# A change to a kernel

A Trainium2 kernel in raw Bass. Each change is traced through the code before it is run; then its result is given, and at the end why.

## The inputs

From the reference program:

~~~python
kernel_name = 'mk_vit_tower_d1_tok_img768_r4_a7be16'
~~~

The reference program's inputs, by name, type and shape:

~~~text
x: float32 [64, 3, 224, 224]
L0_tok_ln1_g: float32 [768]
L0_tok_ln1_b: float32 [768]
L0_tok_W: float32 [768, 192]
L0_tok_b: float32 [192]
L0_tok_ln2_g: float32 [192]
L0_tok_ln2_b: float32 [192]
L0_attn_w_qkv: float32 [576, 192]
L0_attn_b_qkv: float32 [576]
L0_attn_w_proj: float32 [192, 192]
L0_attn_b_proj: float32 [192]
L0_ffn_ln1_g: float32 [192]
L0_ffn_ln1_b: float32 [192]
L0_ffn_in_w: float32 [576, 192]
L0_ffn_in_b: float32 [576]
L0_ffn_out_w: float32 [192, 192]
L0_ffn_out_b: float32 [192]
L0_ffn_mlp_w1: float32 [192, 768]
L0_ffn_mlp_b1: float32 [768]
L0_ffn_mlp_w2: float32 [768, 192]
L0_ffn_mlp_b2: float32 [192]
L0_ffn_ln2_g: float32 [192]
L0_ffn_ln2_b: float32 [192]
L0_ffn_gate_w: float32 [4, 192]
L0_ffn_gate_b: float32 [4]
L0_ffn_exp_w1: float32 [4, 192, 768]
L0_ffn_exp_b1: float32 [4, 768]
L0_ffn_exp_w2: float32 [4, 768, 192]
L0_ffn_exp_b2: float32 [4, 192]
~~~

## The kernel

This version passes the check below. Parts that the changes do not touch are left out, as marked.

~~~python
import itertools
from contextlib import ExitStack
import concourse.bass as bass
from concourse import mybir
ALU = mybir.AluOpType
ACT = mybir.ActivationFunctionType
AX = mybir.AxisListType
F32 = mybir.dt.float32
F16 = mybir.dt.float16
EPS = 1e-5
WSCALE = 16.0
RSQRT_OPS = 2
COUNT_NAMES = itertools.count()
def wait(eng, sem, value):
    if not isinstance(value, int) or value > 0:
        eng.wait_ge(sem, value)
# ... lines 17 to 23 left out
        for sem, value in counts:
# ... lines 25 to 29 left out
        for sem, value in known:
            wait(eng, sem, value)
def attention_phase(nc, block, layers, patch_args, heads=12):
    n_tok, dim = layers[0][0].shape
    name = "a"
    NL = len(layers)
# ... lines 36 to 39 left out
    NU = NL * UL
# ... lines 41 to 43 left out
    tail = dim - 128
# ... lines 45 to 60 left out
        return nc.dram_tensor(f"{name}_{label}", shape, dt, kind="Internal").ap()
    qk_scr = scratch("qk", (2, 2, 3, dim, unit_t), F16)
    inv_scr = scratch("recip", (SUMS, half_t), F32)
    with ExitStack() as ctx:
        def sb(label, shape, dt):
            return ctx.enter_context(nc.sbuf_tensor(f"{name}_{label}", shape, dt))
        def ps(label, shape, dt=F32):
            return ctx.enter_context(nc.psum_tensor(f"{name}_{label}", shape, dt))
        def sem(label):
            return ctx.enter_context(nc.semaphore(f"{name}_{label}"))
# ... lines 71 to 76 left out
        ident = sb("ident", [128, 128], F32)
        lo_mask = sb("lo_mask", [128, 1], F32)
# ... lines 79 to 84 left out
        wf = sb("wf", [128, 2, 3 * dim], F32)
        wh = [sb(f"wh{i}", [128, 2, 3 * dim], F16) for i in range(NL)]
        wl = [sb(f"wl{i}", [128, 2, 3 * dim], F16) for i in range(NL)]
# ... lines 88 to 96 left out
        gcol = sb("gcol", [128, 2], F32)
        bcol = sb("bcol", [128, 2], F32)
# ... lines 99 to 101 left out
        mv = sb("mv", [half_t, 4, 2], F32)
# ... lines 103 to 118 left out
        w_in = [sem(f"w_in{i}") for i in range(NL)]
# ... lines 120 to 131 left out
        xn_s = sem("xn_s")
# ... lines 133 to 173 left out
        USES = {
# ... lines 175 to 178 left out
        def last_reader(use, step):
            order = [u for u in USES if BANK[u] == BANK[use]]
            for back in range(1, 4 * len(order)):
                at = order.index(use) - back
                _, kind, s, per_unit, this = USES[order[at % len(order)]]
# ... lines 184 to 394 left out
        def gpsimd_program(pool, patches):
# ... lines 396 to 437 left out
            def scale_tokens(u, b, layer):
                at, var = scale_ops(u, layer), mv[:, :, 1]
                scale, shift = scales[b], shifts[b]
# ... lines 441 to 459 left out
            def norm_tokens(u, b, layer):
                at, n, scale, shift = scale_ops(u, layer), 1 + layer, scales[b], shifts[b]
# ... lines 462 to 495 left out
        def scalar_program(act, patches):
# ... lines 497 to 618 left out
            def high_rows(u, b, m, layer):
                for which in range(2):
                    wait(act, scr_s[which], 64 * (u - 1))
                wait(act, qk_s, QB * u + m + 1)
                act.activation(qkh[b][:, m, :], misc[BANK[f"QK{m}"]][:, 0:unit_t], ACT.Identity,
                               bias=bq16[layer][:, m:m + 1]).then_inc(qh_s, 1)
# ... lines 625 to 647 left out
        def vector_program(dve, patches):
# ... lines 649 to 820 left out
            def low_rows(u, b, m, layer):
                for which in range(2):
                    wait(dve, scr_s[which], 64 * (u - 1))
                wait(dve, qh_s, QB * u + m + 1)
                dve.scalar_tensor_tensor(out=qkl[b][:, m, :], in0=misc[BANK[f"QK{m}"]][:, 0:unit_t],
                                         scalar=bq16[layer][:, m:m + 1], in1=qkh[b][:, m, :],
                                         op0=ALU.add, op1=ALU.subtract).then_inc(ql_s, 1)
# ... lines 828 to 838 left out
        def tensor_program(pe, patches):
# ... lines 840 to 852 left out
            def bias_products():
                pe.wait_ge(w_f[1], W_READY[1])
                for m in range(QB):
                    cs = slice(m * 128, (m + 1) * 128)
# ... lines 857 to 999 left out
            def rows(bank, u, b, m, layer):
                wait(pe, xl_s, 2 * (u + 1))
                cs = slice(m * 128, (m + 1) * 128)
# ... lines 1003 to 1015 left out
            def turn_rows(bank, u, part):
                if part == 0:
                    wait(pe, xn_s, NORM * u + 4)
                else:
                    wait(pe, xn_s, NORM * (u + 1))
                for t in range(4):
                    at = bank[:, t * half_t:(t + 1) * half_t]
                    if part == 0:
                        ins = pe.transpose(at, xn[:, t, 0:128], ident[0:half_t, 0:half_t])
                    else:
                        ins = pe.transpose(at, xn[:, t, 128:256], ident[0:half_t, 0:half_t])
                ins.then_inc(xt_s, 1)
# ... lines 1028 to 1090 left out
        ins = pe.matmul(out, lhs, rhs, start=(i == 0), stop=(i == len(terms) - 1))
    return ins
def tokenize_phase(nc, outer, block, img, dst, ln1_g, ln1_b, w, bias, ln2_g, ln2_b, told,
# ... lines 1094 to 1099 left out
    R = G_IMG * G_ROWS
# ... lines 1101 to 1104 left out
    feats, dim = w.shape
    KT = feats // 128
    line = patch * side
    UPG = cols // 2
    NU = n_groups * UPG
    half = feats // 2
    assert n_img % G_IMG == 0 and KT % 2 == 0
    with ExitStack() as ctx:
        def sb(label, shape, dt):
            return ctx.enter_context(nc.sbuf_tensor(f"t_{label}", shape, dt))
        def ps(label, shape, dt=F32):
            return ctx.enter_context(nc.psum_tensor(f"t_{label}", shape, dt))
        def sem(label):
            return outer.enter_context(nc.semaphore(f"t_{label}"))
        rows = [nc.alloc_sbuf_tensor_at("t_rows0", [R, chans, line], F32, offset=told["rows0"]), sb("rows1", [R, chans, line], F32)]
        ident = sb("ident", [128, 128], F32)
        ones = sb("ones", [128, R], F32)
        wraw = sb("wraw", [128, KT, dim], F32)
        wf = sb("wf", [128, KT, dim], F32)
        wh = sb("wh", [128, KT, dim], F16)
        wl = sb("wl", [128, KT, dim], F16)
        gcol = sb("gcol", [128, KT], F32)
        bcol = sb("bcol", [128, KT], F32)
        g16 = sb("g16", [128, KT], F32)
# ... lines 1129 to 1138 left out
        mv = [sb(f"mv{i}", [R, 4, 2], F32) for i in range(2)]
        rstd = [sb(f"rstd{i}", [R, 4], F32) for i in range(3)]
# ... lines 1141 to 1152 left out
        consts, w_in, col_in, row_in, w_ok, bp_s = sem("consts"), sem("w_in"), sem("col_in"), sem("row_in"), sem("w_ok"), sem("bp_s")
        rows_in = [sem(f"rows_in{i}") for i in range(2)]
        st_s, mv_s, norm_s = sem("st_s"), sem("mv_s"), sem("norm_s")
        xn_s, tr_s, xh_s, xl_s = sem("xn_s"), sem("tr_s"), sem("xh_s"), sem("xl_s")
# ... lines 1157 to 1207 left out
        def _(pool):
# ... lines 1209 to 1224 left out
            def step(s, kinds):
# ... lines 1226 to 1231 left out
                if "A" in kinds or "C" in kinds:
                    at = NORM * (s - FIRST)
                    cs = slice(0 if "A" in kinds else 2, 4 if "C" in kinds else 2)
# ... lines 1235 to 1250 left out
        def _(act):
# ... lines 1252 to 1266 left out
            def step(s, kinds):
                if "B" in kinds:
# ... lines 1269 to 1271 left out
                    for t in range(2):
                        wait(act, norm_s, NORM * (u + 1))
                        wait(act, tr_s, 2 * (u - 1) + t + 1)
                        act.activation(xn[t][:].rearrange("r (a x) -> r a x", x=patch), patches(rows[gb], 2 * v + t), ACT.Identity,
                                       scale=rstd[u % 3][:, t:t + 1], bias=shift[u % 3][:, t:t + 1]).then_inc(xn_s, 1)
# ... lines 1277 to 1282 left out
            def normalise(u, b):
                wait(act, norm_s, NORM * (u - FIRST + 1))
                wait(act, out_s[u % YN], 16 * (u // YN))
                for t in range(2):
                    act.activation(yn[u % YN][:, t, :], yp[b][0:R, t * dim:(t + 1) * dim], ACT.Identity,
                                   scale=rstd[u % 3][:, 2 + t:3 + t], bias=shift[u % 3][:, 2 + t:3 + t]).then_inc(yn_s, 1)
# ... lines 1289 to 1344 left out
        def _(pe):
# ... lines 1346 to 1352 left out
            def step(s, kinds):
# ... lines 1354 to 1362 left out
                if "C" in kinds:
                    u, b = s, s % 2
                    for t in range(2):
# ... lines 1366 to 1368 left out
                        ins = products(pe, yp[b][0:R, t * dim:(t + 1) * dim],
                                       [(x[b][t][:, k, :], m[:, k, :]) for k in range(KT) for x, m in ((xh, wh), (xh, wl), (xl, wh))]
# ... lines 1371 to 1373 left out
def ffn_phase(nc, x3, h1, out, mlp, experts, ln_g, ln_b, gate_w, gate_b):
    n_tok, dim = x3.shape
    hid = mlp[0].shape[1]
    n_exp = experts[0].shape[0]
    NF = n_exp + 1
    P = 128
    T = 2 * P
    NU = n_tok // T
    CH = hid // P
    tail = dim - P
    MLP = n_exp
    LAYERS = [n_exp, 0, 1, 2, 3]
# ... lines 1386 to 1392 stand in the diff
    first_unit = [sum(sizes[:b]) for b in range(len(sizes))]
    NB = len(sizes)
    assert sum(sizes) == NU and n_exp == 4 and n_tok % T == 0 and CH == 6
    assert all(u % RING + n <= RING for u, n in zip(first_unit, sizes))
# ... lines 1397 to 1399 left out
    w1s = [experts[0][e] for e in range(n_exp)] + [mlp[0]]
    w2s = [experts[2][e] for e in range(n_exp)] + [mlp[2]]
# ... lines 1402 to 1408 stand in the diff
        def sem(label):
            return ctx.enter_context(nc.semaphore(f"f_{label}"))
        ident = sb("ident", [P, P], F32)
        lo_mask = sb("lo_mask", [P, 1], F32)
        row_mask = sb("row_mask", [P, 1], F32)
        ones = sb("ones", [P, P], F16)
        before = sb("before", [P, P], F16)
        w1f = [sb(f"w1f{i}", [P, 2, hid], F32) for i in range(2)]
        w2f = [sb(f"w2f{i}", [P, CH, dim], F32) for i in range(2)]
        w1h = sb("w1h", [P, NF, 2, hid], F16)
        w1l = sb("w1l", [P, NF, 2, hid], F16)
        w2h = sb("w2h", [P, NF, CH, dim], F16)
        w2l = sb("w2l", [P, NF, CH, dim], F16)
        b1c = sb("b1c", [P, NF, CH], F32)
        b2f = sb("b2f", [P, NF, dim], F32)
        b2h = sb("b2h", [P, NF, dim], F16)
        b2r = sb("b2r", [P, NF, dim], F16)
# ... lines 1426 to 1430 left out
        gcol = sb("gcol", [P, 2], F32)
        bcol = sb("bcol", [P, 2], F32)
# ... lines 1433 to 1439 stand in the diff
        place = sb("place", [P, T], F32)
        id_col = sb("id_col", [P, 4], F16)
        tile_no = sb("tile_no", [P, NT], F32)
# ... lines 1443 to 1447 left out
        x4 = [sb(f"x4_{i}", [P, 2, dim], F32) for i in range(3)]
        acc = [sb(f"acc{i}", [P, 2, dim], F32) for i in range(3)]
        stats = sb("stats", [P, 2, 6], F32)
# ... lines 1451 to 1457 stand in the diff
        hl = [sb(f"hl{i}", [P, CH, T], F16) for i in range(2)]
        lg = sb("lg", [P, BMAX, n_exp], F32)
# ... lines 1460 to 1470 left out
        idxf = sb("idxf", [P, BMAX, 2], F32)
        free_no = sb("free_no", [P, 4, n_exp], F32)
# ... lines 1473 to 1479 stand in the diff
        pad_at = sb("pad_at", [P, n_exp], I32)
# ... lines 1481 to 1485 left out
        past = sb("past", [P, n_exp, NT], F32)
        expert_f = sb("expert_f", [P, NT], F32)
# ... lines 1488 to 1503 stand in the diff
        small_in = sem("small_in")
        b1_in = sem("b1_in")
        w_sc = sem("w_sc")
        w_hi = sem("w_hi")
        w_lo = sem("w_lo")
# ... lines 1509 to 1525 left out
        xn_s = sem("xn_s")
        tm_s = sem("tm_s")
# ... lines 1528 to 1535 left out
        sc_s = [sem(f"sc_s{i}") for i in range(4)]
# ... lines 1537 to 1541 left out
        mine_s = sem("mine_s")
# ... lines 1543 to 1552 stand in the diff
        ehl_s = sem("ehl_s")
# ... lines 1554 to 1557 left out
        XN, PRE, POST = 3, 11, 6
# ... lines 1559 to 1564 left out
        W_DMAS = 4
        n_small = 2 * NF - 1 + 2 + 2 * 3
        N_CONST = 27
        def prep_step(n):
            return 3 * n
        @block.sync
        def _(sp):
            def load_weights(n):
# ... lines 1573 to 1578 stand in the diff
                sp.dma_start(w2f[n % 2][:], w2s[f].rearrange("(c p) e -> p c e", p=P)).then_inc(w_in[n % 2], 16)
# ... lines 1580 to 1588 left out
            for f in [MLP, *range(n_exp)]:
                sp.dma_start(b1c[:, f, :], b1s[f].rearrange("(c p) -> p c", p=P), allow_slow_non_contiguous=True).then_inc(b1_in if f == MLP else small_in, 16)
            load_unit(1)
            sp.wait_ge(consts, 4)
            for f in range(NF):
                sp.dma_start(b2f[0:2, f, :], b2s[f].partition_broadcast(2)).then_inc(small_in, 16)
            sp.dma_start(graw[:], gate_w).then_inc(small_in, 16)
            sp.dma_start(gb[:], gate_b.partition_broadcast(P)).then_inc(small_in, 16)
            for col, vec in ((gcol, ln_g), (bcol, ln_b)):
                v = vec.rearrange("(p o) -> p o", o=1)
                sp.dma_start(col[:, 0:1], v[0:P]).then_inc(small_in, 16)
                for part in range(2):
                    sp.dma_start(col[part * tail:(part + 1) * tail, 1:2], v[P:dim]).then_inc(small_in, 16)
            load_weights(1)
# ... lines 1603 to 1609 stand in the diff
                sp.dma_start(o_rows[:, 2 * u:2 * u + 2, :], acc[u % 3][:]).then_inc(out_s, 16)
            for s in range(NU + 2):
                if s + 2 < NU:
                    load_unit(s + 2)
                for n in range(2, NF):
                    if s == prep_step(n) - 2:
                        load_weights(n)
                if s >= 2:
                    store(s - 2)
# ... lines 1619 to 1625 stand in the diff
                sp.wait_ge(sc_s[j], 16 * NU)
# ... lines 1627 to 1635 stand in the diff
        def _(pool):
            pool.memset(ident[:], 0.0).then_inc(consts, 1)
            pool.memset(lo_mask[:], -1.0).then_inc(consts, 1)
            pool.wait_ge(consts, 2)
            pool.affine_select(out=ident[:], in_=ident[:], compare_op=ALU.not_equal, fill=1.0, base=0,
                               pattern=[[-1, P]], channel_multiplier=1).then_inc(consts, 1)
            pool.memset(lo_mask[0:64, :], 0.0).then_inc(first_s, 1)
# ... lines 1643 to 1652 left out
            pool.memset(zrows[:], 0.0).then_inc(consts, 1)
            pool.memset(zero16[:], 0.0).then_inc(consts, 1)
            pool.memset(xr[:], 0.0).then_inc(consts, 1)
            pool.memset(padrows[:], 0.0).then_inc(consts, 1)
# ... lines 1657 to 1666 left out
            pool.iota(zrows[:, :, ID], pattern=[[P, 2]], base=0, channel_multiplier=1, allow_small_or_imprecise_dtypes=True).then_inc(consts, 1)
            pool.iota(choice[:], pattern=[[1, 2], [0, n_exp]], base=0, channel_multiplier=0, allow_small_or_imprecise_dtypes=True).then_inc(consts, 1)
            pool.iota(region[:], pattern=[[CAP, n_exp]], base=0, channel_multiplier=0, allow_small_or_imprecise_dtypes=True).then_inc(consts, 1)
            pool.iota(expert_no[:], pattern=[[1, n_exp]], base=0, channel_multiplier=0, allow_small_or_imprecise_dtypes=True).then_inc(consts, 1)
            pool.iota(place[:], pattern=[[1, T]], base=0, channel_multiplier=0, allow_small_or_imprecise_dtypes=True).then_inc(consts, 1)
            pool.iota(tile_no[:], pattern=[[1, NT]], base=0, channel_multiplier=0, allow_small_or_imprecise_dtypes=True).then_inc(consts, 1)
            pool.iota(unit_ends[:], pattern=[[T, NU]], base=0, channel_multiplier=0, allow_small_or_imprecise_dtypes=True).then_inc(consts, 1)
            def scatter(u, tiles):
                b = batch_of[u]
                wait(pool, idx_s, b + 1)
                for t in tiles:
                    for c in range(2):
# ... lines 1679 to 1685 stand in the diff
                if due:
                    scatter(done, (0,))
                if 2 <= s < NU + 2:
                    u = s - 2
                    wait(pool, mv_s, 2 * (u + 1))
                    wait(pool, xn_s, XN * u)
                    rsqrt(pool, rsqrt_s, u * RSQRT_OPS, mv[:, :, 1], rstd[:], eps[:], minus_half[:])
# ... lines 1693 to 1702 left out
            for i in range(NT):
# ... lines 1704 to 1707 left out
                for t in range(2):
                    pool.indirect_dma_start(out, bass.IndirectOffsetOnAxis(ap=idg[i % 3][:, t:t + 1], axis=0), yo[i % 3][:, t, :], None,
                                            compute_op=ALU.add).then_inc(add_s[t], 16)
        @block.scalar
        def _(act):
# ... lines 1713 to 1725 stand in the diff
                wait(act, p1_s, 3 * (u - 1))
                act.copy(mh[u % 2][:].rearrange("p a t -> p (a t)"), tx[:, 0:2 * T]).then_inc(mh_s, 1)
            def hidden(u, pair):
# ... lines 1729 to 1733 left out
                for c in (2 * pair, 2 * pair + 1):
# ... lines 1735 to 1740 stand in the diff
                for part in range(2):
                    act.activation(xf[:, part, :], tm[:, part * T:(part + 1) * T], ACT.Identity,
                                   scale=gcol[:, part:part + 1], bias=bcol[:, part:part + 1]).then_inc(xf_s, 1)
# ... lines 1744 to 1746 left out
            for s in range(NU + 6):
                if 1 <= s <= NU:
                    hidden(s - 1, 2)
                for n in range(1, NF):
                    if s == prep_step(n):
                        high_parts(n)
# ... lines 1753 to 1758 stand in the diff
                if s < NU:
# ... lines 1760 to 1762 left out
                if s - 5 in batch_end:
                    b = batch_end[s - 5]
# ... lines 1765 to 1776 stand in the diff
                wait(act, ehl_s, q - 2)
                for c in (2 * pair, 2 * pair + 1):
# ... lines 1779 to 1793 stand in the diff
            def small_parts():
# ... lines 1795 to 1799 left out
                dve.scalar_tensor_tensor(out=b2r[:], in0=b2h[:], scalar=row_mask[:, 0:1], in1=b2f[:],
                                         op0=ALU.mult, op1=ALU.add).then_inc(g_f, 1)
# ... lines 1802 to 1811 stand in the diff
                dve.tensor_tensor(ml[u % 2][:, 0, :], tx[:, 0:T], mh[u % 2][:, 0, :], ALU.subtract).then_inc(ml_s, 1)
                dve.scalar_tensor_tensor(out=ml[u % 2][:, 1, :], in0=mh[u % 2][:, 1, :], scalar=lo_mask[:, 0:1], in1=tx[:, T:2 * T],
                                         op0=ALU.mult, op1=ALU.add).then_inc(ml_s, 1)
            def low_hidden(u, pair):
                if pair == 0:
                    wait(dve, p2_s, 2 * (u - 1))
                wait(dve, hh_s, CH * u + 2 * (pair + 1))
                wait(dve, hf_s, CH * u + 2 * (pair + 1))
                dve.tensor_tensor(hl[u % 2][:, 2 * pair:2 * pair + 2, :], hf[pair][:], hh[u % 2][:, 2 * pair:2 * pair + 2, :],
                                  ALU.subtract).then_inc(hl_s, 1)
            def residual(u):
                wait(dve, p2_s, 2 * (u + 1))
                wait(dve, xn_s, XN * (u - 2))
                wait(dve, x_in[u % 4], 48 * (u // 4 + 1))
                dve.scalar_tensor_tensor(out=x4[u % 3][:], in0=p2[u % 2][:, 0:2 * dim].rearrange("p (t d) -> p t d", t=2),
                                         scalar=1.0 / WSCALE, in1=xin[u % 4][:, :, 0:dim],
                                         op0=ALU.mult, op1=ALU.add).then_inc(x4_s, 1)
                dve.wait_ge(x4_s, u + 1)
                for t in range(2):
                    dve.bn_stats(stats[:, t, :], x4[u % 3][:, t, :]).then_inc(st_s, 1)
                wait(dve, rsqrt_s, RSQRT_OPS * u)
                wait(dve, out_s, 16 * (u - 2))
                dve.tensor_tensor(acc[u % 3][:], x4[u % 3][:], hres[u % 4][:], ALU.add).then_inc(acc_s, 1)
                dve.wait_ge(st_s, 2 * (u + 1))
                dve.memset(spacer[:], 0.0)
# ... lines 1837 to 1851 stand in the diff
                wait(dve, route, PRE * batch_of[u])
                dve.tensor_tensor(lg[:, at:at + 2, :], pg[:, 0:2 * n_exp].rearrange("p (t e) -> p t e", t=2),
                                  gb[:].unsqueeze(1).to_broadcast([P, 2, n_exp]), ALU.add).then_inc(lg_s, 1)
            def choose(b):
                m, at = 2 * sizes[b], PRE * b
# ... lines 1857 to 1864 left out
                dve.tensor_tensor(ge[:, 0:m], ge[:, 0:m], below[:].unsqueeze(1).to_broadcast(four), ALU.mult).then_inc(route, 1)
                dve.tensor_tensor(gt[:, 0:m], gt[:, 0:m], above[:].unsqueeze(1).to_broadcast(four), ALU.mult).then_inc(route, 1)
# ... lines 1867 to 1877 left out
                dve.scalar_tensor_tensor(out=clg[:, 0:m], in0=rank[:, 0:m], scalar=2.0, in1=lg[:, 0:m], op0=ALU.is_lt, op1=ALU.mult).then_inc(route, 1)
# ... lines 1879 to 1881 left out
                dve.scalar_tensor_tensor(out=dlg[:, 0:m], in0=csum[:, 0:m].to_broadcast([P, m, n_exp]), scalar=-0.5, in1=lg[:, 0:m],
                                         op0=ALU.mult, op1=ALU.add).then_inc(route, 1)
# ... lines 1884 to 1913 left out
            def free_marks(k):
                e, t = k // 4, k % 4
                wait(dve, freed_s, k - 3)
                dve.tensor_scalar(free_oh[k % 4][:], place[:], free_no[:, t, e:e + 1], None, ALU.is_equal).then_inc(mark_s, 1)
# ... lines 1918 to 1923 left out
            for s in range(NU + 7):
# ... lines 1925 to 1930 left out
                for n in range(1, NF):
                    if s == prep_step(n):
# ... lines 1933 to 1939 left out
                if s < NU:
# ... lines 1941 to 1946 stand in the diff
                        free_numbers()
# ... lines 1948 to 1956 left out
            steps = [P, n_exp, NT]
            dve.wait_ge(idx_s, NB)
            dve.tensor_tensor(count[:], last, region[:], ALU.subtract).then_inc(tab_s, 1)
            dve.tensor_copy(pad_at[:], last).then_inc(tab_s, 1)
            dve.wait_ge(free_s, 4)
            dve.tensor_tensor(padid[:], free_id[:], ids[:, 0:2].unsqueeze(2).to_broadcast([P, 2, n_exp]), ALU.subtract).then_inc(tab_s, 1)
# ... lines 1963 to 1967 left out
            dve.tensor_tensor(padid[:], padid[:], few[:].unsqueeze(1).to_broadcast([P, 2, n_exp]), ALU.mult).then_inc(tab_s, 1)
# ... lines 1969 to 1974 left out
            dve.tensor_scalar(skip[:], tiles[:], -float(T), float(CAP), ALU.mult, ALU.add).then_inc(tab_s, 1)
# ... lines 1976 to 1982 left out
            dve.tensor_reduce(expert_f[:].unsqueeze(2), past[:, 0:SPARE].rearrange("p e i -> p i e"), AX.X, ALU.add).then_inc(tab_s, 1)
            dve.wait_ge(tab_s, 15)
            dve.tensor_tensor(past[:], past[:], skip[:].unsqueeze(2).to_broadcast(steps), ALU.mult).then_inc(tab_s, 1)
# ... lines 1986 to 1989 left out
            dve.scalar_tensor_tensor(out=row_f[:], in0=tile_no[:], scalar=float(T), in1=row_f[:], op0=ALU.mult, op1=ALU.add).then_inc(tab_s, 1)
# ... lines 1991 to 2004 stand in the diff
                    wait(dve, e2_s, 2 * (i - 1))
                wait(dve, ehf_s, CH * i + 2 * (pair + 1))
                dve.tensor_copy(hh[i % 2][:, cs, :], hf[pair][:]).then_inc(ehh_s, 1)
                dve.wait_ge(ehh_s, 3 * i + pair + 1)
                dve.tensor_tensor(hl[i % 2][:, cs, :], hf[pair][:], hh[i % 2][:, cs, :], ALU.subtract).then_inc(ehl_s, 1)
            def weigh(i):
                wait(dve, xg_s[i % 3], 16 * (i // 3 + 1))
# ... lines 2012 to 2019 stand in the diff
                wait(dve, e2_s, 2 * (i + 1))
                wait(dve, gate_s, i + 1)
# ... lines 2022 to 2028 stand in the diff
                if i >= 2:
                    weighted(i - 2)
                if 1 <= i <= NT:
# ... lines 2032 to 2039 stand in the diff
        def _(pe):
            pe.wait_ge(consts, 3)
            def small_parts():
                pe.wait_ge(consts, N_CONST)
                pe.wait_ge(small_in, 16 * n_small)
                pe.transpose(pg[:, 0:n_exp], graw[:, 0:P], ident[0:n_exp, 0:n_exp])
                pe.transpose(pg[0:tail, n_exp:2 * n_exp], graw[:, P:dim], ident[0:n_exp, 0:n_exp]).then_inc(g_t, 1)
            def turn_tokens(u):
                wait(pe, x_in[u % 4], 48 * (u // 4 + 1))
                wait(pe, ml_s, 2 * u)
                for part in range(2):
                    for t in range(2):
                        ins = pe.transpose(tx[:, part * T + t * P:part * T + (t + 1) * P], xin[u % 4][:, t, part * P:(part + 1) * P], ident[:])
                ins.then_inc(tx_s, 1)
            def first_product(u, c):
# ... lines 2055 to 2059 left out
                cs, h, l = slice(c * P, (c + 1) * P), mh[u % 2], ml[u % 2]
                ins = products(pe, p1[q % 2][:, (c % 2) * T:(c % 2) * T + T],
                               [(w1h[:, MLP, 0, cs], h[:, 0, :]), (w1l[:, MLP, 0, cs], h[:, 0, :]), (w1h[:, MLP, 0, cs], l[:, 0, :]),
                                (w1h[:, MLP, 1, cs], l[:, 1, :]), (w1l[:, MLP, 1, cs], l[:, 1, :])])
                if c % 2 == 1:
                    ins.then_inc(p1_s, 1)
            def second_product(u, c):
# ... lines 2067 to 2070 left out
                ts = slice(t * P, (t + 1) * P)
                o = p2[u % 2][:, t * dim:(t + 1) * dim]
                for j in (first, first + 1):
                    pe.matmul(o, hh[u % 2][:, j, ts], w2h[:, MLP, j, :], start=(j == 0), stop=False)
                    pe.matmul(o, hh[u % 2][:, j, ts], w2l[:, MLP, j, :], start=False, stop=False)
                    pe.matmul(o, hl[u % 2][:, j, ts], w2h[:, MLP, j, :], start=False, stop=False)
                if u == 0 and c == 2:
# ... lines 2078 to 2090 stand in the diff
                wait(pe, lg_s, u)
                for t in range(2):
                    ins = products(pe, pg[:, t * n_exp:(t + 1) * n_exp],
                                   [(xf[:, part, t * P:(t + 1) * P], gf[:, part, :]) for part in range(2)])
                ins.then_inc(pg_s, 1)
            def prefix(b):
# ... lines 2097 to 2118 left out
            pe.wait_ge(w_lo, 2)
            for s in range(NU + 6):
                if s == 1:
                    small_parts()
                for c in range(CH):
# ... lines 2124 to 2126 left out
                        second_product(s - 1, c)
                    if c == 1 and 3 <= s < NU + 3:
# ... lines 2129 to 2159 stand in the diff
                t, first = c // 3, 2 * (c % 3)
                if c == 0:
                    wait(pe, y_s, 2 * (i - 1))
                wait(pe, ehl_s, 3 * i + c % 3 + 1)
                ts = slice(t * P, (t + 1) * P)
                o = p2[i % 2][:, t * dim:(t + 1) * dim]
                for j in (first, first + 1):
                    high = w2h[:, bass.ds(e, 1), j, :].rearrange("p a d -> p (a d)")
                    low = w2l[:, bass.ds(e, 1), j, :].rearrange("p a d -> p (a d)")
# ... lines 2169 to 2171 left out
                if c % 3 == 2:
                    bias = b2r[:, bass.ds(e, 1), :].rearrange("p a d -> p (a d)")
# ... lines 2174 to 2180 stand in the diff
                    e = pe.value_load(expert_i[0:1, i:i + 1], min_val=0, max_val=n_exp - 1)
                for c in range(CH):
                    if i < NT:
# ... lines 2184 to 2191 stand in the diff
    def scratch(label):
        return nc.dram_tensor(label, (n_tok, dim), F32, kind="Internal").ap()
# ... lines 2194 to 2222 left out
~~~

## The check

Each version is built for the chip and then run in the instruction-level simulator with its race detector on. The run must end, and the outputs must be finite and agree with the reference within bounds. A version can fail by a data race, a semaphore race, a deadlock, NaN or inf, wrong values, a read of memory that it has not written, or a refusal by the build. The simulator fills memory that was never written with NaN and refuses most reads of bytes that still belong to an earlier tile. The race detector takes semaphore waits and drains, with what follows from them, as order. Queue order serves between TensorE's matmuls and transposes, except in the row-tile case below; on another engine it does not order a compute instruction's write after an earlier compute instruction's read, whatever the distance. It also counts as data races, when nothing orders them, two engines on one PSUM bank and 32-partition quadrant, reads included; two matmuls from different row tiles of one tiling mode into one bank and quadrant; and two Pool instructions in which different Q7 cores both read or both write the same 16 partitions, the cores being counted from each operand's start partition. A wait on an engine's compute instruction covers its earlier compute instructions. Most reads of SBUF or PSUM bytes last written under another tensor's name are refused, padding included.

## Change 1, to the kernel above

~~~diff
--- before.py
+++ after.py
@@ -1386,7 +1386,10 @@
     CAP = n_tok + T
     SPARE = n_exp - 1
     NT = 2 * NU + SPARE
-    DUP, COMB, ID, RW = dim, dim + tail, dim + tail + n_exp, dim + tail + n_exp + 4
+    HIGH, LOW_TAIL, LOW, META = dim, dim + tail, dim + tail + P, 400
+    WORDS = META // 2
+    COMB, ID = LOW // 2, LOW // 2 + n_exp
+    assert dim - P == tail == 64 and LOW == 3 * P and ID < WORDS
     sizes = [5] * 8 + [2, 2, 2, 1, 1, 1]
     RING = 10
     BMAX = 2 * max(sizes)
@@ -1402,7 +1405,7 @@
     b1s = [b1_e[e] for e in range(n_exp)] + [mlp[1]]
     b2s = [b2_e[e] for e in range(n_exp)] + [mlp[3]]
     I32, U32 = mybir.dt.int32, mybir.dt.uint32
-    listed = nc.dram_tensor("f_listed", (n_exp * CAP + SPARE * T, RW), F32, kind="Internal").ap()
+    listed = nc.dram_tensor("f_listed", (n_exp * CAP + SPARE * T, META), F16, kind="Internal").ap()
     with ExitStack() as ctx:
         def sb(label, shape, dt):
             return ctx.enter_context(nc.sbuf_tensor(f"f_{label}", shape, dt))
@@ -1433,7 +1436,7 @@
         eps = sb("eps", [P, 2], F32)
         minus_half = sb("minus_half", [P, 2], F32)
         ids = sb("ids", [P, 2 * NU], F32)
-        zrows = sb("zrows", [P, 2, RW], F32)
+        zrows = sb("zrows", [P, 2, WORDS], F32)
         choice = sb("choice", [P, 2, n_exp], F32)
         region = sb("region", [P, n_exp], F32)
         expert_no = sb("expert_no", [P, n_exp], F32)
@@ -1451,7 +1454,10 @@
         mv = sb("mv", [P, 2, 2], F32)
         rstd = sb("rstd", [P, 2], F32)
         spacer = sb("spacer", [P, 1], F32)
-        xr = sb("xr", [P, 2 * RING, RW], F32)
+        xr = sb("xr", [P, 2 * RING, WORDS], F32)
+        xr16 = xr.bitcast(F16)
+        xnf = [sb(f"xnf{i}", [P, 2, 256], F32) for i in range(3)]
+        g16 = sb("g16", [P, 2], F32)
         xf = sb("xf", [P, 2, T], F32)
         hf = [sb(f"hf{i}", [P, 2, T], F32) for i in range(3)]
         hh = [sb(f"hh{i}", [P, CH, T], F16) for i in range(2)]
@@ -1473,7 +1479,7 @@
         free_oh = [sb(f"free_oh{i}", [P, T], F16) for i in range(4)]
         zero16 = sb("zero16", [P, 2 * n_exp], F16)
         free_id = sb("free_id", [P, 2, n_exp], F32)
-        padrows = sb("padrows", [P, n_exp, 2, RW], F32)
+        padrows = sb("padrows", [P, n_exp, 2, WORDS], F32)
         count = sb("count", [P, n_exp], F32)
         few = sb("few", [P, n_exp], F32)
         padid = sb("padid", [P, 2, n_exp], F32)
@@ -1488,16 +1494,14 @@
         expert_i = sb("expert_i", [P, NT], I32)
         row_f = sb("row_f", [P, NT], F32)
         row_i = sb("row_i", [P, NT], I32)
-        xg = [sb(f"xg{i}", [P, 2, RW], F32) for i in range(3)]
+        xg = [sb(f"xg{i}", [P, 2, WORDS - LOW // 2], F32) for i in range(3)]
+        xe = [sb(f"xe{i}", [P, 3, T], F16) for i in range(3)]
         mine = sb("mine", [P, 2, n_exp], F32)
         gate = [sb(f"gate{i}", [P, 2, 1], F32) for i in range(3)]
         idg = [sb(f"idg{i}", [P, 2], U32) for i in range(3)]
-        eh = [sb(f"eh{i}", [P, 2, T], F16) for i in range(2)]
-        el = [sb(f"el{i}", [P, 2, T], F16) for i in range(2)]
         yo = [sb(f"yo{i}", [P, 2, dim], F32) for i in range(3)]
         bank = [ctx.enter_context(nc.psum_tensor(f"f_bank{i}", [P, 512], F32)) for i in range(8)]
         p1, p2, tx, tm, pg, pos = bank[0:2], bank[2:4], bank[4], bank[5], bank[6], bank[7]
-        tg = bank[4:6]
         consts = sem("consts")
         first_s = sem("first_s")
         w_in = [sem(f"w_in{i}") for i in range(2)]
@@ -1543,10 +1547,11 @@
         pad_s = sem("pad_s")
         zero_s = sem("zero_s")
         xg_s = [sem(f"xg_s{i}") for i in range(3)]
-        tg_s = sem("tg_s")
-        ef_s = sem("ef_s")
-        eh_s = sem("eh_s")
-        el_s = sem("el_s")
+        xe_s = [sem(f"xe_s{i}") for i in range(3)]
+        split_s = sem("split_s")
+        g16_s = sem("g16_s")
+        fold_s = sem("fold_s")
+        bias_s = sem("bias_s")
         e1_s = sem("e1_s")
         ehf_s = sem("ehf_s")
         ehh_s = sem("ehh_s")
@@ -1573,6 +1578,7 @@
                 f = LAYERS[n]
                 if n >= 2:
                     sp.wait_ge(w_lo, 2 * (n - 1))
+                    wait(sp, fold_s, n - 2)
                 sp.dma_start(w1f[n % 2][:, 0, :], w1s[f][0:P]).then_inc(w_in[n % 2], 16)
                 for part in range(2):
                     sp.dma_start(w1f[n % 2][part * tail:(part + 1) * tail, 1, :], w1s[f][P:dim]).then_inc(w_in[n % 2], 16)
@@ -1603,7 +1609,7 @@
             sp.wait_ge(consts, N_CONST)
             for k in range(SPARE):
                 at = n_exp * CAP + k * T
-                sp.dma_start(listed[at:at + T, :].rearrange("(t p) d -> p t d", p=P), zrows[:]).then_inc(zero_s, 16)
+                sp.dma_start(listed[at:at + T, :].rearrange("(t p) d -> p t d", p=P), zrows.bitcast(F16)[:]).then_inc(zero_s, 16)
             def store(u):
                 wait(sp, acc_s, u + 1)
                 wait(sp, out_s, 16 * u)
@@ -1619,7 +1625,7 @@
             sp.wait_ge(tab_s, PADS_READY)
             for e in range(n_exp):
                 at = sp.value_load(pad_at[0:1, e:e + 1], min_val=0, max_val=n_exp * CAP - T)
-                sp.dma_start(listed[bass.ds(at, T), :].rearrange("(t p) d -> p t d", p=P), padrows[:, e]).then_inc(pad_s, 16)
+                sp.dma_start(listed[bass.ds(at, T), :].rearrange("(t p) d -> p t d", p=P), padrows.bitcast(F16)[:, e]).then_inc(pad_s, 16)
             sp.wait_ge(pad_s, 16 * n_exp)
             sp.wait_ge(zero_s, 16 * SPARE)
             for j in range(4):
@@ -1627,9 +1633,10 @@
             sp.wait_ge(tab_s, TABLES)
             for i in range(NT):
                 at = sp.value_load(row_i[0:1, i:i + 1], min_val=0, max_val=n_exp * CAP + (SPARE - 1) * T)
-                wait(sp, tg_s, i - 2)
+                wait(sp, e1_s, 3 * (i - 2))
+                sp.dma_start_transpose(xe[i % 3][:], listed[bass.ds(at, T), 0:LOW]).then_inc(xe_s[i % 3], 16)
                 wait(sp, gate_s, i - 2)
-                sp.dma_start(xg[i % 3][:], listed[bass.ds(at, T), :].rearrange("(t p) d -> p t d", p=P)).then_inc(xg_s[i % 3], 16)
+                sp.dma_start(xg[i % 3].bitcast(F16)[:], listed[bass.ds(at, T), LOW:META].rearrange("(t p) d -> p t d", p=P)).then_inc(xg_s[i % 3], 16)
             sp.wait_ge(add_s[0], 16 * NT)
             sp.wait_ge(add_s[1], 16 * NT)
         @block.gpsimd
@@ -1679,7 +1686,7 @@
                         j = 2 * t + c
                         wait(pool, sc_s[j], 16 * u)
                         pool.indirect_dma_start(listed, bass.IndirectOffsetOnAxis(ap=idx[b % 4][:, 2 * (u - first_unit[b]) + t, c:c + 1], axis=0),
-                                                xr[:, 2 * (u % RING) + t, :], None).then_inc(sc_s[j], 16)
+                                                xr16[:, 2 * (u % RING) + t, :], None).then_inc(sc_s[j], 16)
             done = 0
             for s in range(NU + 6):
                 due = done < NU and first_unit[batch_of[done]] + sizes[batch_of[done]] - 1 <= s - 6
@@ -1713,13 +1720,19 @@
             def small_parts():
                 act.wait_ge(small_in, 16 * n_small)
                 act.mul(b2f[:], b2f[:], WSCALE).then_inc(w_sc, 1)
+                act.mul(g16[:], gcol[:], WSCALE).then_inc(g16_s, 1)
                 act.wait_ge(g_t, 1)
                 act.copy(gf[:, 0, :], pg[:, 0:n_exp]).then_inc(g_f, 1)
                 act.copy(gf[0:tail, 1, :], pg[0:tail, n_exp:2 * n_exp]).then_inc(g_f, 1)
             def high_parts(n):
                 f = LAYERS[n]
                 act.wait_ge(w_in[n % 2], 16 * W_DMAS * (n // 2 + 1))
-                act.mul(w1h[:, f], w1f[n % 2][:], WSCALE).then_inc(w_hi, 1)
+                if n == 0:
+                    act.mul(w1h[:, f], w1f[n % 2][:], WSCALE).then_inc(w_hi, 1)
+                else:
+                    act.wait_ge(g16_s, 1)
+                    act.mul(w1h[:, f, 0], w1f[n % 2][:, 0, :], g16[:, 0:1])
+                    act.mul(w1h[:, f, 1], w1f[n % 2][:, 1, :], g16[:, 1:2]).then_inc(w_hi, 1)
                 act.mul(w2h[:, f], w2f[n % 2][:], WSCALE).then_inc(w_hi, 1)
             def high_tokens(u):
                 wait(act, tx_s, u + 1)
@@ -1735,6 +1748,12 @@
                     src = p1[q % 2][:, (c % 2) * T:(c % 2) * T + T]
                     act.activation(hh[u % 2][:, c, :], src, ACT.Gelu, bias=b1c[:, MLP, c:c + 1], scale=1.0 / WSCALE).then_inc(hh_s, 1)
                     act.activation(hf[pair][:, c % 2, :], src, ACT.Gelu, bias=b1c[:, MLP, c:c + 1], scale=1.0 / WSCALE).then_inc(hf_s, 1)
+            def high_rows(u):
+                at = 2 * (u % RING)
+                wait(act, xn_s, XN * u + 2)
+                for j in range(4):
+                    wait(act, sc_s[j], 16 * (u - RING + 1))
+                act.copy(xr16[:, at:at + 2, 0:dim], xnf[u % 3][:, :, 0:dim]).then_inc(split_s, 1)
             def affine_tokens(u):
                 wait(act, tm_s, u + 1)
                 wait(act, pg_s, u)
@@ -1753,6 +1772,7 @@
                 if s < NU:
                     hidden(s, 0)
                 if 3 <= s < NU + 3:
+                    high_rows(s - 3)
                     affine_tokens(s - 3)
                 if s + 1 < NU:
                     high_tokens(s + 1)
@@ -1765,12 +1785,6 @@
                     m = 2 * sizes[b]
                     wait(act, route, PRE * (b + 1))
                     act.activation(th[:, 0:m], dlg[:, 0:m], ACT.Tanh).then_inc(th_s, 1)
-            def affine_rows(i):
-                wait(act, tg_s, i + 1)
-                wait(act, el_s, 2 * i)
-                for part in range(2):
-                    act.activation(xf[:, part, :], tg[i % 2][:, part * T:(part + 1) * T], ACT.Identity,
-                                   scale=gcol[:, part:part + 1], bias=bcol[:, part:part + 1]).then_inc(ef_s, 1)
             def expert_hidden(i, pair, e):
                 q = 3 * i + pair
                 wait(act, e1_s, q + 1)
@@ -1779,15 +1793,13 @@
                     act.activation(hf[pair][:, c % 2, :], p1[q % 2][:, (c % 2) * T:(c % 2) * T + T], ACT.Gelu,
                                    bias=b1c[:, bass.ds(e, 1), c], scale=1.0 / WSCALE).then_inc(ehf_s, 1)
             act.wait_ge(tab_s, TABLES)
-            affine_rows(0)
+            act.wait_ge(bias_s, n_exp)
             for i in range(NT + 1):
                 if i >= 1:
                     expert_hidden(i - 1, 2, e)
                 if i < NT:
                     e = act.value_load(expert_i[0:1, i:i + 1], min_val=0, max_val=n_exp - 1)
                     expert_hidden(i, 0, e)
-                    if i + 1 < NT:
-                        affine_rows(i + 1)
                     expert_hidden(i, 1, e)
         @block.vector
         def _(dve):
@@ -1802,10 +1814,24 @@
                 dve.tensor_copy(id_col[:], ids[:, 0:4]).then_inc(g_f, 1)
             def low_parts(n):
                 f = LAYERS[n]
-                for j, (wf, wh, wl) in enumerate(((w1f[n % 2], w1h, w1l), (w2f[n % 2], w2h, w2l))):
-                    dve.wait_ge(w_hi, 2 * n + j + 1)
-                    dve.scalar_tensor_tensor(out=wl[:, f], in0=wf[:], scalar=WSCALE, in1=wh[:, f],
+                dve.wait_ge(w_hi, 2 * n + 1)
+                if n == 0:
+                    dve.scalar_tensor_tensor(out=w1l[:, f], in0=w1f[0][:], scalar=WSCALE, in1=w1h[:, f],
                                              op0=ALU.mult, op1=ALU.subtract).then_inc(w_lo, 1)
+                else:
+                    dve.wait_ge(g16_s, 1)
+                    for part in range(2):
+                        ins = dve.scalar_tensor_tensor(out=w1l[:, f, part], in0=w1f[n % 2][:, part, :], scalar=g16[:, part:part + 1],
+                                                       in1=w1h[:, f, part], op0=ALU.mult, op1=ALU.subtract)
+                    ins.then_inc(w_lo, 1)
+                dve.wait_ge(w_hi, 2 * n + 2)
+                dve.scalar_tensor_tensor(out=w2l[:, f], in0=w2f[n % 2][:], scalar=WSCALE, in1=w2h[:, f],
+                                         op0=ALU.mult, op1=ALU.subtract).then_inc(w_lo, 1)
+            def folded_bias(n):
+                f = LAYERS[n]
+                dve.wait_ge(small_in, 16 * n_small)
+                dve.wait_ge(fold_s, n)
+                dve.tensor_tensor(b1c[:, f, :], b1c[:, f, :], pg[:, 16 + CH * f:16 + CH * f + CH], ALU.add).then_inc(bias_s, 1)
             def low_tokens(u):
                 wait(dve, mh_s, u + 1)
                 wait(dve, p1_s, 3 * (u - 1))
@@ -1837,15 +1863,21 @@
                 for t in range(2):
                     dve.bn_aggr(mv[:, t, :], stats[:, t, :]).then_inc(mv_s, 1)
             def normed(u):
-                at = 2 * (u % RING)
                 wait(dve, rsqrt_s, RSQRT_OPS * (u + 1))
-                for j in range(4):
-                    wait(dve, sc_s[j], 16 * (u - RING + 1))
+                wait(dve, tm_s, u - 2)
+                wait(dve, split_s, 3 * (u - 2))
                 for t in range(2):
-                    dve.tensor_scalar(xr[:, at + t, 0:dim], x4[u % 3][:, t, :], mv[:, t, 0:1], rstd[:, t:t + 1],
+                    dve.tensor_scalar(xnf[u % 3][:, t, 0:dim], x4[u % 3][:, t, :], mv[:, t, 0:1], rstd[:, t:t + 1],
                                       ALU.subtract, ALU.mult).then_inc(xn_s, 1)
                 dve.wait_ge(xn_s, XN * u + 2)
-                dve.tensor_copy(xr[:, at:at + 2, DUP:DUP + tail], xr[:, at:at + 2, P:dim]).then_inc(xn_s, 1)
+                dve.tensor_copy(xnf[u % 3][:, :, dim:256], xnf[u % 3][:, :, P:dim]).then_inc(xn_s, 1)
+            def low_rows(u):
+                at = 2 * (u % RING)
+                wait(dve, split_s, 3 * u + 1)
+                dve.tensor_tensor(xr16[:, at:at + 2, HIGH:LOW_TAIL], xnf[u % 3][:, :, P:dim], xr16[:, at:at + 2, P:dim],
+                                  ALU.subtract).then_inc(split_s, 1)
+                dve.tensor_tensor(xr16[:, at:at + 2, LOW_TAIL:LOW], xnf[u % 3][:, :, 0:P], xr16[:, at:at + 2, 0:P],
+                                  ALU.subtract).then_inc(split_s, 1)
             def logits(u):
                 at = 2 * (u - first_unit[batch_of[u]])
                 wait(dve, pg_s, u + 1)
@@ -1941,6 +1973,11 @@
                     low_hidden(s, 1)
                 if s == 0:
                     small_parts()
+                if 3 <= s < NU + 3:
+                    low_rows(s - 3)
+                for n in range(1, NF):
+                    if s == prep_step(n) + 1:
+                        folded_bias(n)
                 if s - 5 in batch_end:
                     place_rows(batch_end[s - 5])
                     if s == FREE:
@@ -1991,14 +2028,6 @@
             dve.wait_ge(tab_s, 19)
             dve.tensor_copy(row_i[:], row_f[:]).then_inc(tab_s, 1)
             dve.wait_ge(tab_s, TABLES)
-            def split_rows(i):
-                wait(dve, ef_s, 2 * (i + 1))
-                wait(dve, e1_s, 3 * (i - 1))
-                dve.tensor_copy(eh[i % 2][:], xf[:]).then_inc(eh_s, 1)
-                dve.wait_ge(eh_s, i + 1)
-                dve.tensor_tensor(el[i % 2][:, 0, :], xf[:, 0, :], eh[i % 2][:, 0, :], ALU.subtract).then_inc(el_s, 1)
-                dve.scalar_tensor_tensor(out=el[i % 2][:, 1, :], in0=eh[i % 2][:, 1, :], scalar=lo_mask[:, 0:1], in1=xf[:, 1, :],
-                                         op0=ALU.mult, op1=ALU.add).then_inc(el_s, 1)
             def split_hidden(i, pair):
                 cs = slice(2 * pair, 2 * pair + 2)
                 if pair == 0:
@@ -2012,8 +2041,8 @@
                 for t in range(2):
                     wait(dve, add_s[t], 16 * (i - 2))
                 dve.scalar_tensor_tensor(out=mine[:], in0=expert_no[:].unsqueeze(1).to_broadcast([P, 2, n_exp]), scalar=expert_f[:, i:i + 1],
-                                         in1=xg[i % 3][:, :, COMB:ID], op0=ALU.is_equal, op1=ALU.mult).then_inc(mine_s, 1)
-                dve.tensor_copy(idg[i % 3][:], xg[i % 3][:, :, ID]).then_inc(mine_s, 1)
+                                         in1=xg[i % 3][:, :, 0:n_exp], op0=ALU.is_equal, op1=ALU.mult).then_inc(mine_s, 1)
+                dve.tensor_copy(idg[i % 3][:], xg[i % 3][:, :, n_exp]).then_inc(mine_s, 1)
                 dve.wait_ge(mine_s, 2 * (i + 1))
                 dve.tensor_reduce(gate[i % 3][:], mine[:], AX.X, ALU.add).then_inc(gate_s, 1)
             def weighted(i):
@@ -2022,7 +2051,6 @@
                 for t in range(2):
                     dve.tensor_scalar(yo[i % 3][:, t, :], p2[i % 2][:, t * dim:(t + 1) * dim], gate[i % 3][:, t, 0:1], None,
                                       ALU.mult).then_inc(y_s, 1)
-            split_rows(0)
             for i in range(NT + 2):
                 if i < NT:
                     weigh(i)
@@ -2032,8 +2060,6 @@
                     split_hidden(i - 1, 2)
                 if i < NT:
                     split_hidden(i, 0)
-                if i + 1 < NT:
-                    split_rows(i + 1)
                 if i < NT:
                     split_hidden(i, 1)
         @block.tensor
@@ -2078,13 +2104,21 @@
                     pe.wait_ge(g_f, 4)
                 if c % 3 == 2:
                     pe.matmul(o, ones[:], b2r[:, MLP, :], start=False, stop=True).then_inc(p2_s, 1)
+            def fold(n):
+                f, at = LAYERS[n], 16 + CH * LAYERS[n]
+                pe.wait_ge(w_in[n % 2], 16 * W_DMAS * (n // 2 + 1))
+                pe.wait_ge(small_in, 16 * n_small)
+                for c in range(CH):
+                    cs = slice(c * P, (c + 1) * P)
+                    pe.matmul(pg[:, at + c:at + c + 1], w1f[n % 2][:, 0, cs], bcol[:, 0:1], start=True, stop=False)
+                    ins = pe.matmul(pg[:, at + c:at + c + 1], w1f[n % 2][0:tail, 1, cs], bcol[0:tail, 1:2], start=False, stop=True)
+                ins.then_inc(fold_s, 1)
             def turn_normed(u):
-                at = 2 * (u % RING)
                 wait(pe, xn_s, XN * (u + 1))
                 wait(pe, xf_s, 2 * u)
                 for part in range(2):
                     for t in range(2):
-                        ins = pe.transpose(tm[:, part * T + t * P:part * T + (t + 1) * P], xr[:, at + t, part * P:(part + 1) * P], ident[:])
+                        ins = pe.transpose(tm[:, part * T + t * P:part * T + (t + 1) * P], xnf[u % 3][:, t, part * P:(part + 1) * P], ident[:])
                 ins.then_inc(tm_s, 1)
             def gate_logits(u):
                 wait(pe, xf_s, 2 * (u + 1))
@@ -2129,31 +2163,27 @@
                         turn_normed(s - 3)
                     if c == 1 and s + 1 < NU:
                         turn_tokens(s + 1)
+                    for n in range(1, NF):
+                        if c == 4 and s == prep_step(n):
+                            fold(n)
                     if c == 2 and s - 5 in batch_end:
                         prefix(batch_end[s - 5])
                     if c == 3 and FREE < s <= FREE + 4:
                         free_products(s - FREE - 1)
                     if c == 5 and 3 <= s < NU + 3:
                         gate_logits(s - 3)
-            def turn_rows(i):
-                wait(pe, xg_s[i % 3], 16 * (i // 3 + 1))
-                wait(pe, ef_s, 2 * (i - 1))
-                for part in range(2):
-                    for t in range(2):
-                        ins = pe.transpose(tg[i % 2][:, part * T + t * P:part * T + (t + 1) * P], xg[i % 3][:, t, part * P:(part + 1) * P], ident[:])
-                ins.then_inc(tg_s, 1)
             def expert_first(i, c, e):
                 q = 3 * i + c // 2
                 if c == 0:
-                    wait(pe, el_s, 2 * (i + 1))
+                    wait(pe, xe_s[i % 3], 16 * (i // 3 + 1))
                 if c % 2 == 0:
                     wait(pe, ehf_s, 2 * q - 2)
-                cs, h, l = slice(c * P, (c + 1) * P), eh[i % 2], el[i % 2]
+                cs, x = slice(c * P, (c + 1) * P), xe[i % 3]
                 def weights(w, part):
                     return w[:, bass.ds(e, 1), part, cs].rearrange("p a c -> p (a c)")
                 ins = products(pe, p1[q % 2][:, (c % 2) * T:(c % 2) * T + T],
-                               [(weights(w1h, 0), h[:, 0, :]), (weights(w1l, 0), h[:, 0, :]), (weights(w1h, 0), l[:, 0, :]),
-                                (weights(w1h, 1), l[:, 1, :]), (weights(w1l, 1), l[:, 1, :])])
+                               [(weights(w1h, 0), x[:, 0, :]), (weights(w1l, 0), x[:, 0, :]), (weights(w1h, 0), x[:, 2, :]),
+                                (weights(w1h, 1), x[:, 1, :]), (weights(w1l, 1), x[:, 1, :])])
                 if c % 2 == 1:
                     ins.then_inc(e1_s, 1)
             def expert_second(i, c, e):
@@ -2174,7 +2204,6 @@
                     pe.matmul(o, ones[:], bias, start=False, stop=True).then_inc(e2_s, 1)
             pe.wait_ge(w_lo, 2 * NF)
             pe.wait_ge(tab_s, TABLES)
-            turn_rows(0)
             e = last = None
             for i in range(NT + 1):
                 if i < NT:
@@ -2184,8 +2213,6 @@
                         expert_first(i, c, e)
                     if i >= 1:
                         expert_second(i - 1, c, last)
-                    if c == 2 and i + 1 < NT:
-                        turn_rows(i + 1)
                 last = e
 def vit_tower(nc, a, out):
     n_tok, dim = out.shape[0] * out.shape[1], out.shape[2]
~~~

### Trace

1. Hunks in order.
- Row layout: `listed` becomes F16, META = 400 wide. With tail = 64 and dim = 192: HIGH 192, LOW_TAIL 256, LOW 384, WORDS 200, COMB 192, ID 196.
- `zrows`, `padrows`, `xr` shrink to 200 words. New are `xr16`, `xnf[3]`, `g16`, `xe[3]`; `xg` is 8 words; `eh`, `el`, `tg` go.
- Semaphores: `xe_s`, `split_s`, `g16_s`, `fold_s`, `bias_s` come; `tg_s`, `ef_s`, `eh_s`, `el_s` go.
- SP: `load_weights` waits on `fold_s`; zero and pad stores use F16 views; the expert loop gets a transposing DMA into `xe`.
- Pool: the scatter reads `xr16`.
- ACT: `g16`, gain-scaled `w1h`, `high_rows`; `affine_rows` goes; a wait `bias_s >= 4`.
- DVE: `low_parts` uses `g16`; `folded_bias` reads `pg`; `normed` writes `xnf`; `low_rows`; `split_rows` goes; `weigh` is reindexed.
- PE: `fold` writes `pg`; `turn_normed` reads `xnf`; `turn_rows` goes; `expert_first` reads `xe`.

2. Row layout. Halves 0:192 hold the high part, 192:256 the low tail, 256:384 the low head, 384:400 the metadata (words 192 to 199). Transposed in blocks of 128, `x[:, 0]` is high 0:128, `x[:, 1]` is high tail over low tail, `x[:, 2]` is low 0:128. Part 1 of `w1f` holds the tail rows twice and `gcol[:, 1]` is loaded twice, so the five products pair correctly. `xg[:, :, 0:n_exp]` is words 192 to 195 and `xg[:, :, n_exp]` is word 196, which equals ID. The arithmetic agrees.

3. `split_s` counts. ACT adds 1 and DVE adds 2 per unit. `low_rows(0)` waits for 1, met only by `high_rows(0)`; `low_rows(1)` waits for 4. Could `high_rows(1)` increment before `low_rows(0)` ends? It needs `xn_s >= 5`, from `normed(1)`. A wait on that instruction covers DVE's earlier ones, so the increments stay in order, provided `normed(s - 2)` is not placed before `low_rows(s - 3)`. The call of `normed` is in lines left out.

4. Reuse of `xnf`. `normed(3)` rewrites `xnf[0]` after `tm_s >= 1` (`turn_normed(0)`) and `split_s >= 3` (`high_rows(0)` and both of `low_rows(0)`). These three readers are covered. Columns 192:256 are written by the copy before `xn_s` reaches `XN * (u + 1)`, which PE waits for.

5. The `xr` ring. `high_rows(10)` waits `sc_s[j] >= 16` before it rewrites slot 0, and `low_rows(10)` follows through `split_s >= 31`. The scatter waits on `idx_s`, raised in `place_rows`, which DVE runs at step s = last unit + 5, after `low_rows` at unit + 3. That orders it. The zeroing under the name `xr` and the reads through its bitcast touch one tensor.

6. `fold` and the weight slot. `fold(n)` runs at s = 3, 6, 9, 12 and raises `fold_s` to n. `load_weights(3)` at s = 7 overwrites `w1f[1]`, read by `fold(1)`, and waits `fold_s >= 1`. `load_weights(4)` waits for 2, covering `fold(2)` on slot 0. `load_weights(2)` has no earlier fold on slot 0. These counts are right.

7. `fold` writes bank 6 (`pg`), columns 16 + 6f onward, all 128 partitions; f = 0 gives 16:22 and f = 3 gives 34:40. Its waits are `w_in` and `small_in` alone. Among the other users of the bank: ACT copies `pg[:, 0:n_exp]` and `pg[0:tail, ...]` in `small_parts`; DVE `logits(u)` reads `pg[:, 0:8]`; PE `gate_logits`. The Trainium skill, "PSUM — Partial Sum Buffer", states that two engines on one bank and quadrant collide even at disjoint columns, so each pair needs an order.

8. `fold(1)` at s = 3, c = 4. No `logits` has run, since `gate_logits(0)` comes at c = 5. The ACT copies increment `g_f`, and PE has passed `pe.wait_ge(g_f, 4)` at u = 0, c = 2. The full count of `g_f` is 4. Later PE waits on `hh_s`-derived counts also follow ACT's copies. No fault shows here.

9. `fold(2)` at s = 6, c = 4 against `logits(2)`. `gate_logits(2)` ran at s = 5, c = 5 and raised `pg_s` to 3; DVE `logits(2)` reads the bank after that. PE first waits for it by `wait(pe, lg_s, u)` in `gate_logits(3)`, at s = 6, c = 5, one slot after `fold(2)`. Does another PE wait of step 6 cover it? `second_product(5, 2)` needs `low_hidden(5, 2)`, and `turn_normed(3)` needs `normed(3)`. Either covers the read only if DVE issues `logits(2)` ahead of it. The place of `logits` in the DVE loop is left out, so this pair stays open.

10. `folded_bias(1)` at DVE step 4 reads `pg[:, 16:22]` after `fold_s >= 1`. It comes after `low_hidden(4, 1)` and `low_rows(1)`. PE writes the bank in `gate_logits(0)` (s = 3, c = 5) and `gate_logits(1)` (s = 4, c = 5).
- Against `gate_logits(0)`: `low_hidden(4, 1)` waits on `hh_s`, which follows `p1_s` of PE step 4, later than `gate_logits(0)`. Ordered.
- Against `gate_logits(1)`, PE first: `low_hidden(4, 1)` implies PE step 4 up to c = 3 only. `low_rows(1)` implies `high_rows(1)`, which waits on DVE. `fold_s >= 1` is step 3. None reaches c = 5 of step 4. A wait `pg_s >= 2` in `logits(1)` earlier in DVE step 4 would have to precede `low_hidden(4, 1)`; no printed line places it there.
- DVE first: PE has no wait on `bias_s` anywhere. `gate_logits(1)` waits `xf_s >= 4` and `lg_s >= 1`. `xf_s` comes from `affine_tokens(1)`, which ACT issues before `hidden(4, 1)`, so before anything after `low_hidden(4, 1)`. `lg_s >= 1` is `logits(0)`; it covers `folded_bias(1)` only if `logits(0)` is issued after it in step 4, in the tail of the loop that is left out.

11. The two open pairs pull against each other. With `logits(s - 4)` early in DVE step s, step 9 may close, but `lg_s >= 1` precedes `folded_bias(1)` and the pair in step 10 is unordered. With it late in step s, step 10 closes, but `logits(2)` is then issued after every DVE instruction that PE can have waited on by s = 6, c = 4, and `fold(2)` is unordered with it. With `logits(s - 3)` at the very end of DVE step s, after `folded_bias`, step 9 closes through `low_hidden(5, 2)`, but `folded_bias(1)` precedes `logits(1)` and PE's `lg_s >= 1` is from step 3, so step 10 fails again. Each of these placements leaves one PE write and one DVE read of bank 6 without order.

12. Written bits. Each `start=True` in `fold` clears the bank's bits, not its data, and each two-matmul group ends before the next begins. The second matmul contracts over 64 rows from partition 0, the first over 128; they are of different tile sizes and both start at row 0. The sums are right.

13. The transposing DMA. The dtype is 2-byte, the destination is SBUF and SP is the only transposing stream, as the Trainium skill, "DMA: Bandwidth & Descriptors", requires. How a 256 × 384 source maps onto `[128, 3, 256]` the Trainium skill does not say. At i = 3, `e1_s >= 3` covers the readers of `xe[0]`.

14. Removed waits. `affine_rows` and `split_rows` took `tg_s`, `ef_s`, `el_s`, `eh_s` with them; `xf` and banks 4 and 5 are unused in the expert stage. ACT's `bias_s >= 4` orders the `b1c` update before the expert Gelu. Net SBUF growth is a few KiB and the total cannot be formed.

15. Weighing. Layout, counts and slot reuse close. A refusal of the transposing DMA or of space would come first but has no printed support. The bank 6 pair of TensorE write and VectorE read lacks an order for every placement of `logits` tried, and falls at step 4 or 6, before the expert stage. The forecast is a data race, a PSUM bank conflict on `pg`.

Verdict before the run: it fails with a data race (chance of passing: 17 in 100).

### Result

The version failed with a data race.

~~~text
PsumBankConflict: PSUM bank conflict (core 0): DVE READ(f_bank6) and the earlier PE WRITE(f_bank6) both use PSUM bank 6, partitions 0-31, and nothing orders them: the earlier instruction is PE instruction #17226 and engine DVE is only synchronized with PE instructions through #17193.
Prior Instruction I-38257 :  PE Matmult out=[dt.float32@f_bank6_set+4:[[512, 128], [1, 4]]] in=[dt.float32@f_gf_set+4:[[8, 128], [1, 4]], dt.float32@f_xf_set+384:[[512, 128], [1, 128]]] start_tensor_calc=False stop_tensor_calc=True tile_size=(128, 128) tile_position=(0, 0)  update:S[f_pg_s]++1
Current Instruction I-32956 : DVE TensorTensor wait:S[f_fold_s]>=1 out=[dt.float32@f_b1c_set:[[30, 128], [1, 6]]] in=[dt.float32@f_b1c_set:[[30, 128], [1, 6]], dt.float32@f_bank6_set+16:[[512, 128], [1, 6]]] op=AluOpType.add  update:S[f_bias_s]++1
~~~

## Why change 1 failed

Another version passed the same check. Against the failing version (the hunks that bear on the fault; 5 others are left out):

~~~diff
--- before.py
+++ after.py
@@ -1882,6 +1883,9 @@
                 at = 2 * (u - first_unit[batch_of[u]])
                 wait(dve, pg_s, u + 1)
                 wait(dve, route, PRE * batch_of[u])
+                for n in range(1, NF):
+                    if u == prep_step(n) - 3:
+                        folded_bias(n)
                 dve.tensor_tensor(lg[:, at:at + 2, :], pg[:, 0:2 * n_exp].rearrange("p (t e) -> p t e", t=2),
                                   gb[:].unsqueeze(1).to_broadcast([P, 2, n_exp]), ALU.add).then_inc(lg_s, 1)
             def choose(b):
@@ -1975,9 +1979,6 @@
                     small_parts()
                 if 3 <= s < NU + 3:
                     low_rows(s - 3)
-                for n in range(1, NF):
-                    if s == prep_step(n) + 1:
-                        folded_bias(n)
                 if s - 5 in batch_end:
                     place_rows(batch_end[s - 5])
                     if s == FREE:
@@ -2123,6 +2124,9 @@
             def gate_logits(u):
                 wait(pe, xf_s, 2 * (u + 1))
                 wait(pe, lg_s, u)
+                for n in range(1, NF):
+                    if u == prep_step(n) - 3:
+                        fold(n)
                 for t in range(2):
                     ins = products(pe, pg[:, t * n_exp:(t + 1) * n_exp],
                                    [(xf[:, part, t * P:(t + 1) * P], gf[:, part, :]) for part in range(2)])
@@ -2163,9 +2167,6 @@
                         turn_normed(s - 3)
                     if c == 1 and s + 1 < NU:
                         turn_tokens(s + 1)
-                    for n in range(1, NF):
-                        if c == 4 and s == prep_step(n):
-                            fold(n)
                     if c == 2 and s - 5 in batch_end:
                         prefix(batch_end[s - 5])
                     if c == 3 and FREE < s <= FREE + 4:
~~~

`folded_bias(1)` on VectorE reads `pg[:, 16:22]` in bank 6 after waits on `small_in` and `fold_s >= 1` alone. The prior instruction writes 4 columns at offset 4 and raises `pg_s`: the closing matmul of a `gate_logits` call. `fold(1)` runs at s = 3, c = 4, so `fold_s` covers no later TensorE write, and TensorE never waits on `bias_s`. The message names no unit; likely it is `gate_logits(1)` at s = 4, c = 5. Columns 4:8 and 16:22 are disjoint. The deciding rule is in the Trainium skill, "PSUM — Partial Sum Buffer": two engines on one bank and quadrant collide even at disjoint columns. In the passing kernel the only printed VectorE read of `pg` was in `logits`, held between `wait(dve, pg_s, u + 1)` and `wait(pe, lg_s, u)`.

The repair moves both newcomers inside that handshake. `fold(n)` runs in `gate_logits(u)` after `wait(pe, lg_s, u)`, for u = 0, 3, 6, 9. `folded_bias(n)` runs in `logits(u)` after the `pg_s` wait and before the instruction that raises `lg_s`, which the next `gate_logits` waits for. This orders the accesses and is a cure. By that page a chip would be harmed when the two overlap: a collision error and mostly wrong data for the reader.

The trace in hindsight. Step 10 decided it: it set `folded_bias(1)` against `gate_logits(1)`, found that no printed VectorE wait reaches c = 5 of step 4, and saw that TensorE has no wait on `bias_s`. Step 14 was false on space: SBUF use shrinks. The narrower `zrows`, `xr`, `padrows` and `xg` and the removed `eh` and `el` free 17,920 bytes per partition, while `xnf`, `xe` and `g16` add 10,760. This did not bear on the fault. Steps 3, 9, 10 and 11 rested on left-out lines: the places of `normed` and `logits`. The message settles step 11's choice as first met: the read in `folded_bias`, with the matmul earlier. The pair of step 9, `fold(2)` against `logits(2)`, is shown by no run; the passing version does not have it, since `fold` follows `wait(pe, lg_s, u)`. The build accepted the transposing DMA and the space, closing the refusal doubts of steps 13 to 15.

To carry over. When a change parks a new matmul result in spare columns of a PSUM bank already in use, check the new write and the new read against every other engine's use of that bank, in both directions. A semaphore between the new writer and the new reader alone does not order them with the bank's existing traffic.
